# Attention with layer norm, then a gated selective scan with convolution

A Trainium2 kernel in raw Bass, and a series of changes to it. Each change is traced through the code, then its result is given.

`layer0` computes multi-head attention, projection and layer norm into `z_ext`, and `layer1` runs a selective scan with convolution and spectral mixing over it. `layer1` makes 32 iterations of 512 positions, each with 32 groups: `repeat_dt` and `repeat_u` spread per-channel rows into PSUM on the tensor engine, `decay` takes the exponential on the scalar engine, and `times_b` and the scan run on the vector engine. GpSimd multiplies the states by `c_rep`, `sum_states` sums them into `Y_BANK`, and `prepare` meanwhile builds the inputs of the next iteration through the two item banks. Many buffers are small rings or even/odd pairs, and order between engines inside the loop comes from counting semaphores such as `dt_rep`, `da_ready`, `u_rep`, `bu_ready` and `scanned`. `repeat_dt` runs `LEAD` groups ahead, so columns of an iteration past the last are also issued, and `tail` on each compute engine finishes the leftover work.

## The inputs

The reference program's inputs, by name, type and shape:

~~~text
x: float32 [4, 128, 64, 64]
L0_conv_Wq: float32 [128, 128]
L0_conv_bq: float32 [128]
L0_conv_Wk: float32 [128, 128]
L0_conv_bk: float32 [128]
L0_conv_Wv: float32 [128, 128]
L0_conv_bv: float32 [128]
L0_conv_Wo: float32 [128, 128]
L0_conv_bo: float32 [128]
L0_conv_gamma: float32 [128]
L0_conv_beta: float32 [128]
L1_conv_conv_spatial_w: float32 [128, 128, 3, 3]
L1_conv_conv_spatial_b: float32 [128]
L1_conv_conv_spectral_w: float32 [256, 256, 1, 1]
L1_conv_conv_spectral_b: float32 [256]
L1_conv_in_proj_w: float32 [512, 128]
L1_conv_conv1d_w: float32 [256, 1, 4]
L1_conv_conv1d_b: float32 [256]
L1_conv_x_proj_w: float32 [40, 256]
L1_conv_dt_proj_w: float32 [256, 8]
L1_conv_dt_proj_b: float32 [256]
L1_conv_A_log: float32 [256, 16]
L1_conv_D: float32 [256]
L1_conv_out_proj_w: float32 [128, 256]
~~~

## The kernel

This version passes the check below. Parts that the changes do not touch are left out, as marked.

~~~python
import numpy as np
import concourse.bass as bass
import concourse.mybir as mybir
from contextlib import ExitStack
F32, F32R = mybir.dt.float32, mybir.dt.float32r
ACT = mybir.ActivationFunctionType
ALU = mybir.AluOpType
AX = mybir.AxisListType
B, C, H, W = 4, 128, 64, 64
L = H * W
HEADS = 4
D = C // HEADS
SCALE = D ** -0.5
CH = 512
NCH = L // CH
NT = L // 128
PAIRS = NT // 2
QUADS = NT // 4
LN_EPS = 1e-5
LN_EXP = "natural_log_exp_and_others"
PARTS = 3 * D
SHIFT = PARTS + 2
# ... lines 23 to 32 left out
    def part(e, n):
        for s in sems[n::4]:
            e.sem_clear(s)
    with nc.Block() as block:
        @block.vector
        def _(dve):
            part(dve, 0)
        @block.scalar
        def _(act):
            part(act, 1)
        @block.tensor
        def _(pe):
            part(pe, 2)
        @block.gpsimd
        def _(pool):
            part(pool, 3)
def layer0(nc, x, w, z_ext, nb=B):
    qk_split = nc.dram_tensor("qk_split", [2, 2, C, L], F32, kind="Internal").ap()
    with ExitStack() as ctx:
        def sb(name, shape, dt=F32):
            return ctx.enter_context(nc.sbuf_tensor(name, shape, dt))
        names = []
        def sem(name):
            s = ctx.enter_context(nc.semaphore(name))
            names.append(s)
            return s
        ps = ctx.enter_context(nc.psum_tensor("ps", [128, 8, CH], F32))
# ... lines 60 to 80 left out
        def work(i):
            if i < 8:
                return exps[:, i // 2, CH * (i % 2):CH * (i % 2) + CH]
            i -= 8
            return split_buf[:, i // 4, i // 2 % 2, i % 2, :].bitcast(F32)
# ... lines 86 to 104 left out
            def _(pool):
                pool.memset(heads_out[:, 0, 0:W], 0.0).then_inc(zero_ready, 1)
                pool.memset(ones_d[:, :], 1.0)
                pool.memset(eps[:, :], LN_EPS)
                pool.memset(ones_c[:, :], 1.0 / C)
# ... lines 110 to 123 left out
        def load_split(sp, head, i, c0, c1, done):
            for n, part in enumerate(((0, 1, 0), (0, 0, 1))[i]):
                sp.dma_start((q_st, k_st)[i][D * n:D * n + D, head % 2, c0 * CH:c1 * CH].bitcast(F32),
                             qk_split[i, part, D * head:D * head + D, c0 * CH:c1 * CH]).then_inc(done, 16)
        def project(b):
            with nc.Block() as block:
# ... lines 130 to 138 left out
                    def load(c, r):
                        sp.wait_ge(x_used, c + 1)
                        sp.dma_start(xc(r), x[b, :, bass.ts(c, CH)]).then_inc(x_in[r], 16)
# ... lines 142 to 162 left out
                def _(pe):
                    with pe.Fori(0, NCH // 4) as k:
                        for n in range(4):
# ... lines 166 to 169 left out
                            for i in range(2):
                                nc.tensor.matmul(ps[:, 3 * r + i, :], w_sb[:, i, :], xc(n),
                                                 start=True, stop=True).then_inc(q_proj, 1)
                            for j in range(CH // 128):
                                last = nc.tensor.matmul(ps[:, 3 * r + 2, 128 * j:128 * j + 128],
# ... lines 175 to 221 left out
        def attend(h, nxt):
            MAX_BANK, EXP_BANK, OUT_BANK, DEN_BANK = 0, 3, 6, 7
# ... lines 224 to 232 left out
            def pair_sum(u):
                return split_buf[:, u // 4 % 2, u // 2 % 2, u % 2, :].bitcast(F32)
            def free_from(c, t):
                return c * NT + (t if t > 1 else t + 1)
            with nc.Block() as block:
# ... lines 238 to 246 left out
                    def preload():
                        if h is not None:
                            sp.wait_ge(sexp_ready, NCH * NT)
                        for i in range(2):
                            load_split(sp, nxt + 1, i, 0, 1, first_loaded)
# ... lines 252 to 254 left out
                    def store_den(c):
                        sp.wait_ge(den_read, c + 2)
                        row = c * 16 + 4 * h
                        sp.dma_start(denom[row:row + 4, :], den_parts[::D, :]).then_inc(den_stored, 16)
# ... lines 259 to 275 left out
                def _(pe):
                    def max_tile(c, r, t):
# ... lines 278 to 282 left out
                        nc.tensor.matmul(ps[:, MAX_BANK + t % 3, :], q_st[0:PARTS, nbuf, 128 * t:128 * t + 128],
                                         k_st[0:PARTS, nbuf, bass.ts(c, CH)], start=True, stop=True).then_inc(smax_ready, 1)
                    def exp_tile(c, t):
                        pe.wait_ge(exp_done, free_from(c, t))
                        nc.tensor.matmul(ps[:, EXP_BANK + t % 3, :], k_st[0:SHIFT, buf, 128 * t:128 * t + 128],
                                         q_st[0:SHIFT, buf, bass.ts(c, CH)], start=True, stop=True).then_inc(sexp_ready, 1)
                    def scores(c, r, v):
                        for t in range(4 * v, 4 * v + 4):
# ... lines 291 to 294 left out
                    def transpose_max():
                        pe.wait_ge(mneg_ready, 1)
                        nc.tensor.transpose(ps[0:NT, 0, 0:128], mneg[:, :], id_sb[:, :]).then_inc(mt_ready, 1)
# ... lines 298 to 329 left out
                def _(act):
# ... lines 331 to 334 left out
                    def read_out(c):
                        act.wait_ge(av_done, c * PAIRS + PAIRS + 4)
                        nc.scalar.copy(heads_out[:, h, bass.ts(c, CH)], ps[:, OUT_BANK, :]).then_inc(out_read, 1)
                    def part(c, r):
                        for t in range(NT):
# ... lines 340 to 344 left out
                            nc.scalar.activation(exps[:, u % 4, CH * half:CH * half + CH], ps[:, EXP_BANK + t % 3, :],
                                                 ACT.Exp, scale=SCALE).then_inc(exp_done, 1)
                            if t == 3 and (not isinstance(c, int) or c > 0):
                                read_out(c - 1)
# ... lines 349 to 367 left out
                def _(dve):
# ... lines 369 to 372 left out
                    def read_den(c):
                        dve.wait_ge(sum_used, c * PAIRS + PAIRS + 8)
                        dve.wait_ge(den_stored, c * 16 + 16)
                        nc.vector.tensor_copy(den_parts[:, :], ps[:, DEN_BANK, :]).then_inc(den_read, 1)
                    def part(c, r):
                        for t in range(NT):
                            if nxt is not None:
                                dve.wait_ge(smax_ready, c * NT + t + 1)
                                nc.vector.tensor_reduce(mpart[:, c, t:t + 1], ps[:, MAX_BANK + t % 3, :], AX.X, ALU.max).then_inc(smax_done, 1)
                            if t == 3 and h is not None and (not isinstance(c, int) or c > 0):
                                read_den(c - 1)
# ... lines 384 to 388 left out
                    if nxt is not None:
                        dve.wait_ge(smax_done, NCH * NT + 2)
                        nc.vector.tensor_reduce(mneg[:, :], mpart[:, :, :].rearrange("p c t -> p t c"), AX.X, ALU.max,
                                                negate=True).then_inc(mneg_ready, 1)
                        dve.wait_ge(mt_ready, 1)
                        nc.vector.tensor_copy(mrow[:, 0, :], ps[0:NT, 0, 0:128]).then_inc(mrow_hi, 1)
# ... lines 395 to 399 left out
        def take_v():
            with nc.Block() as block:
                @block.vector
                def _(dve):
                    nc.vector.tensor_copy(v_cur[:, :, :, :], v_next[:, :, :, :])
# ... lines 405 to 410 left out
        def finish(b):
            X_IN, RECIP, NORMED, Y, CENTRED, SQUARE, RSTD = range(7)
            buf = lambda what, r: work(2 * what + r)
            Z, SCALED = range(2)
            with nc.Block() as block:
# ... lines 416 to 429 left out
                def _(pe):
                    for step in range(NCH + 3):
                        c = step
                        if c < NCH:
                            if c:
                                pe.wait_ge(log_d, c)
                            nc.tensor.matmul(ps[:, 1, :], sel_d[:, c, :], denom[:, :], start=True, stop=True).then_inc(d_ready, 1)
                            pe.wait_ge(normed, c + 2)
                            for h in range(HEADS):
# ... lines 439 to 442 left out
                        if 0 <= c < NCH:
                            pe.wait_ge(normed, c + 3)
                            pe.wait_ge(y_ready, c + 1)
                            nc.tensor.matmul(ps[:, 2 + r, :], w_sb[:, 3, :], buf(NORMED, r), start=True, stop=True).then_inc(wo_ready, 1)
                        c, r = step - 2, step % 2
                        if 0 <= c < NCH:
                            pe.wait_ge(y_ready, c + 3)
                            pe.wait_ge(centred, c + 1)
                            nc.tensor.matmul(ps[:, 4 + r, :], ones_c[:, :], buf(Y, r), start=True, stop=True).then_inc(mean_ready, 1)
                        c, r = step - 3, (step - 3) % 2
                        if 0 <= c < NCH:
                            pe.wait_ge(squared, c + 1)
                            pe.wait_ge(rstd_ready, c + 1)
                            nc.tensor.matmul(ps[:, 6 + r, :], ones_c[:, :], buf(SQUARE, r), start=True, stop=True).then_inc(var_ready, 1)
                @block.scalar
                def _(act):
                    act.sem_inc(rstd_ready, 2)
                    nc.scalar.preload_act_table_set(LN_EXP)
                    def emit(step, par, stages):
                        if 0 in stages:
                            c, r = step, par
                            act.wait_ge(d_ready, c + 1)
                            act.wait_ge(normed, c + 1)
                            nc.scalar.activation(buf(RECIP, r), ps[:, 1, :], ACT.Ln).then_inc(log_d, 1)
                            act.wait_ge(log_d, c + 1)
                            nc.scalar.activation(buf(RECIP, r), buf(RECIP, r), ACT.Exp, scale=-1.0).then_inc(recip_d, 1)
                        if 2 in stages:
                            c, r = step - 2, par
                            act.wait_ge(centred, c + 3)
                            nc.scalar.activation(buf(SQUARE, r), buf(CENTRED, r), ACT.Square).then_inc(squared, 1)
                        if 3 in stages:
                            c, r = step - 3, (par - 3) % 2
                            act.wait_ge(var_ready, c + 1)
                            act.wait_ge(scaled, c + 1)
                            nc.scalar.activation(buf(RSTD, r), ps[:, 6 + r, :], ACT.Ln, bias=eps[:, 0:1]).then_inc(log_v, 1)
                            act.wait_ge(log_v, c + 1)
                            nc.scalar.activation(buf(RSTD, r), buf(RSTD, r), ACT.Exp, scale=-0.5).then_inc(rstd_ready, 1)
                        if 4 in stages:
                            c = step - 4
                            act.wait_ge(scaled, c + 3)
                            nc.scalar.activation(heads_out[:, Z, bass.ts(c, CH)], heads_out[:, SCALED, bass.ts(c, CH)], ACT.Identity,
                                                 bias=bias[:, 4:5], scale=bias[:, 3:4]).then_inc(z_ready, 1)
                    pipelined(act, NCH, 5, emit)
                @block.vector
                def _(dve):
# ... lines 488 to 490 left out
                    def emit(step, par, stages):
                        if 0 in stages:
                            c, r = step, par
                            dve.wait_ge(o_ready, c + 1)
                            dve.wait_ge(recip_d, c + 1)
                            nc.vector.tensor_tensor(buf(NORMED, r), ps[:, 0, :], buf(RECIP, r), ALU.mult).then_inc(normed, 1)
                        if 1 in stages:
                            c, r = step - 1, (par - 1) % 2
                            dve.wait_ge((x_even, x_odd)[r], (c - r) * 8 + 16)
                            dve.wait_ge(wo_ready, c + 1)
                            nc.vector.scalar_tensor_tensor(buf(Y, r), ps[:, 2 + r, :], bias[:, 2:3], buf(X_IN, r), ALU.add, ALU.add
                                                           ).then_inc(y_ready, 1)
                        if 2 in stages:
                            c, r = step - 2, par
                            dve.wait_ge(mean_ready, c + 1)
                            dve.wait_ge(scaled, c + 1)
                            nc.vector.tensor_tensor(buf(CENTRED, r), buf(Y, r), ps[:, 4 + r, :], ALU.subtract).then_inc(centred, 1)
                        if 3 in stages:
                            c, r = step - 3, (par - 3) % 2
                            dve.wait_ge(rstd_ready, c + 3)
                            nc.vector.tensor_tensor(heads_out[:, SCALED, bass.ts(c, CH)], buf(CENTRED, r), buf(RSTD, r), ALU.mult
                                                    ).then_inc(scaled, 1)
                    pipelined(dve, NCH, 4, emit)
            clear(nc, finish_sems)
        def batch(b, last):
            take_v()
            for h in range(HEADS):
                if h == HEADS - 1:
                    if not last:
                        project(b + 1)
                    attend(h, None if last else 0)
                else:
                    attend(h, h + 1)
            finish(b)
        project(0)
        attend(None, 0)
        if nb > 1:
            with nc.Fori(0, nb - 1) as b:
                batch(b, False)
        batch(nb - 1, True)
def denominators():
    m = np.zeros((128, NCH, HEADS, D), np.float32)
    for c in range(NCH):
        for h in range(HEADS):
            m[16 * c + 4 * h:16 * c + 4 * h + 4, c, h] = 1
    return m.reshape(128, NCH, 128)
ST = 16
GC = 128 // ST
INNER = 2 * C
LC = 512
STEPS = L // LC
ROWS = LC // W
HALO = (ROWS + 2) * W
GROUPS = INNER // GC
RANK = 8
def layer1(nc, z_ext, w, out, nb=B):
    NIT = nb * STEPS
    with ExitStack() as ctx:
        def sb(name, shape, dt=F32):
            return ctx.enter_context(nc.sbuf_tensor(name, shape, dt))
        names = []
        def sem(name):
            s = ctx.enter_context(nc.semaphore(name))
            names.append(s)
            return s
        ps = ctx.enter_context(nc.psum_tensor("ps1", [128, 8, CH], F32))
        DT_BANK, U_BANK, Y_BANK, O_BANK, ITEM_BANK = 0, 2, 4, 5, 6
        win = sb("win", [C, 2 * INNER])
        wtap = sb("wtap", [C, 4, INNER])
        wxd = sb("wxd", [128, 2, 128])
        wdt = sb("wdt", [128, INNER])
        sel_b = sb("sel_b", [128, 128])
        sel_c = sb("sel_c", [128, 128])
        sel_g = sb("sel_g", [128, 8, 128], F32R)
        sel_y = sb("sel_y", [128, 4, 32])
        wconv = sb("wconv", [C, 9, C])
        wspec = sb("wspec", [C, 4, C])
        wmix = sb("wmix", [C, 4, C])
        hilb = sb("hilb", [128, 128])
        wout = sb("wout", [128, 2, C])
        cols = sb("cols", [128, 9])
        a_neg = sb("a_neg", [128, GROUPS])
        carry = sb("carry", [128, STEPS + 1, GROUPS])
        row0 = sb("row0", [128, STEPS, W])
        hil0 = sb("hil0", [128, W])
        za = sb("za", [128, 2, HALO])
        zp = sb("zp", [128, 2, ROWS + 2, W + 2])
        zj = sb("zj", [128, 2, LC])
        xs = sb("xs", [128, 2, 2, LC])
        gz = sb("gz", [128, 2, 2, LC])
        s_dt = sb("s_dt", [128, 2, 4, LC], F32R)
        s_u = sb("s_u", [128, 2, 4, LC], F32R)
        b_rep = sb("b_rep", [128, 2, LC])
        c_rep = sb("c_rep", [128, 2, LC])
        g_t = sb("g_t", [128, 2, LC])
        o_sb = sb("o_sb", [128, 2, LC])
        stage_j = sb("stage_j", [128, ROWS, W])
        edt = sb("edt", [128, 2, LC])
        dt = sb("dt", [128, 2, LC])
        ux = sb("ux", [128, 2, LC])
        xd = sb("xd", [128, LC])
        yt = sb("yt", [128, 2, LC])
        NDA, NBU, NHH, NHC = 8, 4, 8, 8
        d_a = sb("d_a", [128, NDA, LC])
        b_u = sb("b_u", [128, NBU, LC])
        hh = sb("hh", [128, NHH, LC])
        hc = sb("hc", [128, NHC, LC])
        loaded, mixed, a_exp, carry_zero, row_zero, halved = [sem(n) for n in (
            "loaded1", "mixed", "a_exp", "carry_zero", "row_zero", "halved")]
        NLOAD = 15 * 16
        with nc.Block() as block:
            @block.sync
            def _(sp):
                for dst, src in (
                        (win[:, :], w["win"]), (xs[:, :, :, :].rearrange("p a b c -> p (a b c)")[:, 0:4 * INNER],
                                                w["taps"].rearrange("(o k) e -> o (k e)", o=1).to_broadcast([C, 4 * INNER])),
                        (wxd[:, :, :], w["wxd"]), (wdt[:, :], w["wdt"]), (sel_b[:, :], w["sel_b"]), (sel_c[:, :], w["sel_c"]),
                        (hh[:, 0:2, :].rearrange("p a b -> p (a b)"), w["sel_g"]), (sel_y[:, :, :], w["sel_y"]),
                        (wconv[:, :, :], w["wconv"]), (wspec[:, :, :], w["wspec"]), (hilb[:, :], w["hilb"]),
                        (hil0[:, :], w["hil0"].to_broadcast([128, W])), (wout[:, :, :], w["wout"]), (cols[:, :], w["cols"]),
                        (a_neg[:, :], w["a_log"])):
                    sp.dma_start(dst, src).then_inc(loaded, 16)
                sp.wait_ge(loaded, NLOAD)
            @block.gpsimd
            def _(pool):
                pool.memset(zp[:, :, :, :], 0.0)
                pool.memset(carry[:, :, :], 0.0)
                pool.memset(row0[:, :, :], 0.0).then_inc(row_zero, 1)
            @block.scalar
            def _(act):
                act.wait_ge(loaded, NLOAD)
                nc.scalar.activation(a_neg[:, :], a_neg[:, :], ACT.Exp).then_inc(a_exp, 1)
                act.wait_ge(a_exp, 1)
                nc.scalar.mul(a_neg[:, :], a_neg[:, :], -1.0)
            @block.vector
            def _(dve):
                dve.wait_ge(loaded, NLOAD)
                nc.vector.tensor_copy(sel_g[:, :, :].rearrange("p a b -> p (a b)"), hh[:, 0:2, :].rearrange("p a b -> p (a b)"))
                nc.vector.tensor_tensor(wtap[:, :, :],
                                        xs[:, :, :, :].rearrange("p a b c -> p (a b c)")[:, 0:4 * INNER].rearrange("p (k e) -> p k e", k=4),
                                        win[:, 0:INNER].rearrange("p (o e) -> p o e", o=1).to_broadcast([C, 4, INNER]), ALU.mult)
                RR, RI, IR, II = range(4)
                nc.vector.tensor_tensor(wmix[:, 0, :], wspec[:, RR, :], wspec[:, II, :], ALU.add)
                nc.vector.tensor_tensor(wmix[:, 1, :], wspec[:, RR, :], wspec[:, II, :], ALU.subtract)
                nc.vector.tensor_tensor(wmix[:, 2, :], wspec[:, IR, :], wspec[:, RI, :], ALU.subtract)
                nc.vector.tensor_tensor(wmix[:, 3, :], wspec[:, IR, :], wspec[:, RI, :], ALU.add).then_inc(mixed, 1)
                dve.wait_ge(mixed, 1)
                nc.vector.tensor_scalar_mul(wmix[:, :, :], wmix[:, :, :], 0.5).then_inc(halved, 1)
                dve.wait_ge(row_zero, 1)
                nc.vector.tensor_scalar(row0[:, 0, :], hil0[:, :], cols[:, 8:9], None, ALU.mult).then_inc(halved, 1)
                dve.wait_ge(halved, 2)
                nc.vector.tensor_tensor(wconv[:, 4, :], wconv[:, 4, :], wmix[:, 0, :], ALU.add)
                nc.vector.tensor_tensor(row0[:, 0, 0:1], row0[:, 0, 0:1], cols[:, 7:8], ALU.add)
        clear(nc, names)
        (z_in, flipped, item, item_read, sp_log, dt_sum, u_prod, hi_ready, lo_ready,
         dt_rep, u_rep, da_ready, bu_ready, scanned, kept, hc_ready, y_done, y_added, gated, z_used, o_ready, o_copied,
         o_full, o_even, o_odd) = [sem(x) for x in (
             "z_in", "flipped", "item", "item_read", "sp_log", "dt_sum", "u_prod",
             "hi_ready", "lo_ready", "dt_rep", "u_rep", "da_ready", "bu_ready", "scanned", "kept", "hc_ready", "y_done",
             "y_added", "gated", "z_used", "o_ready", "o_copied", "o_full", "o_even", "o_odd")]
        XS, XD, DT, BI, CI, GATE, GI, NITEM = 0, 2, 3, 5, 6, 7, 9, 10
        G = GROUPS
        LEAD = 4
        def ge(e, s, value):
            if not isinstance(value, int) or value > 0:
                e.wait_ge(s, value)
        def column(g):
            half, jj, i = g // 16, g // 4 % 4, g % 4
            return 2 * half + i // 2, jj + 4 * (i % 2)
        def steps(e, prepare, emit, tail):
            for g in range(G):
                prepare(0, 0, g)
            for it in range(2):
                emit(it, it)
            with e.Fori(1, NIT // 2) as k:
                for r in range(2):
                    emit(k * 2 + r, r)
            tail()
        with nc.Block() as block:
            @block.sync
            def _(sp):
                def load(j, p):
                    jw = j if isinstance(j, int) else j % NIT
                    b, lc = jw // STEPS, jw % STEPS
                    ge(sp, z_used, j - 1)
                    ge(sp, flipped, 2 * j)
                    sp.dma_start(za[:, p, :], z_ext[b, :, bass.ds(lc * LC, HALO)]).then_inc(z_in, 16)
                    sp.dma_start(zp[:, p, :, 1:W + 1], z_ext[b, :, bass.ds(lc * LC, HALO)].rearrange("c (h w) -> c h w", w=W)).then_inc(z_in, 16)
# ... lines 679 to 681 left out
                def store(j, p):
                    b, lc = j // STEPS, j % STEPS
                    sp.wait_ge(o_full, j + 1)
                    sp.dma_start(out[b, :, bass.ds(lc * LC, LC)], o_sb[:, p, :]).then_inc((o_even, o_odd)[p], 16)
# ... lines 686 to 699 left out
            def _(pe):
                def bank(n):
                    return ps[:, ITEM_BANK + n % 2, :]
                def begin(j, n):
                    ge(pe, item_read, j * NITEM + n - 1)
                def prepare(j, p, g):
                    if 1 <= g <= 7:
                        if g == 1:
                            pe.wait_ge(z_in, j * 64 + 64)
                        for n in (g - 1,) if g < 7 else (6, 7):
                            h, k = n // 4, n % 4
                            if k == 0:
                                begin(j, XS + h)
                            ins = nc.tensor.matmul(bank(XS + h), wtap[:, k, 128 * h:128 * h + 128],
                                                   za[:, p, W - 3 + k:W - 3 + k + LC], start=(k == 0), stop=(k == 3))
                            if k == 3:
                                ins.then_inc(item, 1)
                    elif g in (11, 12):
                        i = g - 11
                        if i == 0:
                            begin(j, XD)
                            pe.wait_ge(item_read, j * NITEM + XS + 2)
                        ins = nc.tensor.matmul(bank(XD), wxd[:, i, :], xs[:, p, i, :], start=(i == 0), stop=(i == 1))
                        if i == 1:
                            ins.then_inc(item, 1)
                    elif g in (15, 16):
                        n = DT + g - 15
                        begin(j, n)
                        pe.wait_ge(item_read, j * NITEM + XD + 1)
                        nc.tensor.matmul(bank(n), wdt[:, 128 * (g - 15):128 * (g - 15) + 128], xd[:, :], start=True, stop=True
                                         ).then_inc(item, 1)
                    elif g in (19, 20):
                        n = BI + g - 19
                        begin(j, n)
                        nc.tensor.matmul(bank(n), (sel_b, sel_c)[g - 19][:, :], xd[:, :], start=True, stop=True).then_inc(item, 1)
                    elif g in (22, 23):
                        n, h = GATE + g - 22, g - 22
                        begin(j, n)
                        nc.tensor.matmul(bank(n), win[:, INNER + 128 * h:INNER + 128 * h + 128], za[:, p, W:W + LC],
                                         start=True, stop=True).then_inc(item, 1)
                    elif g == 29:
                        begin(j, GI)
                        pe.wait_ge(flipped, j * 2 + 2)
                        for i in range(LC // 128):
                            o = bank(GI)[:, 128 * i:128 * i + 128]
                            nc.tensor.matmul(o, za[:, p, W + 128 * i:W + 128 * i + 128], wmix[:, 2, :], start=True, stop=False)
                            ins = nc.tensor.matmul(o, zj[:, p, 128 * i:128 * i + 128], wmix[:, 3, :], start=False, stop=True)
                        ins.then_inc(item, 1)
                def fill(it, p, n):
                    o = ps[:, O_BANK, :]
                    if n < 9:
                        if n == 0:
                            ge(pe, o_copied, it)
                        dy, dx = n // 3, n % 3
                        nc.tensor.matmul(o.rearrange("p (a b) -> p a b", b=W), wconv[:, n, :], zp[:, p, dy:dy + ROWS, dx:dx + W],
                                         start=(n == 0), stop=False)
                    else:
                        nc.tensor.matmul(o, wmix[:, 1, :], zj[:, p, :], start=False, stop=False).then_inc(z_used, 1)
                def fill_g(it, p):
                    for i in range(LC // 128):
                        nc.tensor.matmul(ps[:, O_BANK, 128 * i:128 * i + 128], g_t[:, p, 128 * i:128 * i + 128], hilb[:, :],
                                         start=False, stop=False)
                def sum_states(it, n):
                    pe.wait_ge(hc_ready, it * G + 4 * n + 4)
                    if n % 4 == 0:
                        ge(pe, y_added, it * 2 + n // 4)
                    for i in range(4):
                        ins = nc.tensor.matmul(ps[32 * i:32 * i + 32, Y_BANK, :], sel_y[:, n % 4, :], hc[:, (4 * n + i) % NHC, :],
                                               start=(n % 4 == 0), stop=(n % 4 == 3))
                    ins.then_inc(y_done, 1)
                def out_proj(it, i):
                    if i == 0:
                        pe.wait_ge(gated, it * 2 + 2)
                    ins = nc.tensor.matmul(ps[:, O_BANK, :], wout[:, i, :], yt[:, i, :], start=False, stop=(i == 1))
                    if i == 1:
                        ins.then_inc(o_ready, 1)
                def repeat_dt(it, p, g):
                    s, j = column(g)
                    if g == 0:
                        pe.wait_ge(lo_ready, it * 4 + 2)
                    ge(pe, da_ready, it * G + g - 1)
                    nc.tensor.matmul(ps[:, DT_BANK + g % 2, :], sel_g[:, j, :], s_dt[:, p, s, :], start=True, stop=True).then_inc(dt_rep, 1)
                def repeat_u(it, p, g):
                    s, j = column(g)
                    if g == 0:
                        pe.wait_ge(lo_ready, it * 4 + 4)
                    ge(pe, bu_ready, it * G + g - 1)
                    nc.tensor.matmul(ps[:, U_BANK + g % 2, :], sel_g[:, j, :], s_u[:, p, s, :], start=True, stop=True).then_inc(u_rep, 1)
                FILLS = (18, 21, 21, 24, 24, 25, 26, 27, 27, 28)
                def emit(it, p):
                    for g in range(G):
                        if isinstance(it, int) and it == g == 0:
                            for d in range(LEAD):
                                repeat_dt(it, p, d)
                        repeat_u(it, p, g)
                        prepare(it + 1, 1 - p, g)
                        if g in (0, 4) and not (isinstance(it, int) and it == 0):
                            sum_states(it - 1, 6 + g // 4)
                        if g in (13, 14) and not (isinstance(it, int) and it == 0):
                            out_proj(it - 1, g - 13)
                        for n in range(10):
                            if FILLS[n] == g:
                                fill(it, p, n)
                        if g == 30:
                            fill_g(it, p)
                        if g >= 8 and g % 4 == 0:
                            sum_states(it, g // 4 - 2)
                        if g + LEAD < G:
                            repeat_dt(it, p, g + LEAD)
                        else:
                            repeat_dt(it + 1, 1 - p, g + LEAD - G)
                def tail():
                    sum_states(NIT - 1, 6)
                    sum_states(NIT - 1, 7)
                    for i in range(2):
                        out_proj(NIT - 1, i)
                steps(pe, prepare, emit, tail)
            @block.scalar
            def _(act):
                def take(j, n):
                    act.wait_ge(item, j * NITEM + n + 1)
                    return ps[:, ITEM_BANK + n % 2, :]
                def silus(dst, j, n, bias):
                    for h in range(2):
                        nc.scalar.activation(dst[:, h, :], take(j, n + h), ACT.Silu, bias=bias(h)).then_inc(item_read, 1)
                    nc.scalar.preload_act_table_set(LN_EXP)
                def high(j, p, stack, src, part):
                    a = slice(64 * part, 64 * part + 64)
                    nc.scalar.copy(stack[a, p, part::2, :], src[a, :, :]).then_inc(hi_ready, 1)
                def prepare(j, p, g):
                    if g == 3:
                        act.wait_ge(z_in, j * 64 + 64)
                        zf = zj[:, p, :].rearrange("p (h w) -> p h w", w=W)
                        nc.scalar.copy(zf[:, :, 0:1], stage_j[:, ::-1, 0:1]).then_inc(flipped, 1)
                        nc.scalar.copy(zf[:, :, 1:W], stage_j[:, ::-1, W - 1:0:-1]).then_inc(flipped, 1)
                    elif g == 10:
                        ge(act, y_added, j * 2 - 2)
                        silus(xs[:, p, :, :], j, XS, lambda h: cols[:, h:h + 1])
                    elif g == 15:
                        nc.scalar.copy(xd[:, :], take(j, XD)).then_inc(item_read, 1)
                    elif g in (19, 20):
                        h = g - 19
                        if h == 0:
                            ge(act, lo_ready, j * 4)
                        nc.scalar.activation(dt[:, h, :], take(j, DT + h), ACT.Relu, bias=cols[:, 2 + h:3 + h])
                        nc.scalar.activation(edt[:, h, :], take(j, DT + h), ACT.Abs, bias=cols[:, 2 + h:3 + h]).then_inc(item_read, 1)
                    elif g == 21:
                        act.wait_ge(item_read, j * NITEM + DT + 2)
                        nc.scalar.activation(edt[:, :, :], edt[:, :, :], ACT.Exp, scale=-1.0).then_inc(sp_log, 1)
                    elif g == 22:
                        act.wait_ge(sp_log, j * 2 + 1)
                        nc.scalar.activation(edt[:, :, :], edt[:, :, :], ACT.Ln, bias=1.0).then_inc(sp_log, 1)
                    elif g in (23, 24):
                        nc.scalar.copy((b_rep, c_rep)[g - 23][:, p, :], take(j, BI + g - 23)).then_inc(item_read, 1)
                    elif g in (25, 26):
                        act.wait_ge(dt_sum, j + 1)
                        high(j, p, s_dt, dt, g - 25)
                    elif g in (27, 28):
                        act.wait_ge(u_prod, j + 1)
                        high(j, p, s_u, ux, g - 27)
                    elif g == 29:
                        ge(act, gated, j * 2 - 2)
                        silus(gz[:, p, :, :], j, GATE, lambda h: 0.0)
                    elif g == 31:
                        nc.scalar.copy(g_t[:, p, :], take(j, GI)).then_inc(item_read, 1)
                KEEP = 6
                def last_state(it, p, g):
                    act.wait_ge(scanned, it * G + g + 1)
                    s, j = column(g)
                    nc.scalar.copy(carry[:, it % STEPS + 1, s * 8 + j:s * 8 + j + 1],
                                   hh[:, g % NHH, LC - 1:LC]).then_inc(kept, 1)
                def decay(it, g):
                    s, j = column(g)
                    act.wait_ge(dt_rep, it * G + g + 1)
                    ge(act, scanned, it * G + g - NDA + 1)
                    nc.scalar.activation(d_a[:, g % NDA, :], ps[:, DT_BANK + g % 2, :], ACT.Exp,
                                         scale=a_neg[:, s * 8 + j:s * 8 + j + 1]).then_inc(da_ready, 1)
                def emit(it, p):
                    for g in range(G):
                        decay(it, g)
                        if g >= KEEP:
                            last_state(it, p, g - KEEP)
                        elif not (isinstance(it, int) and it == 0):
                            last_state(it - 1, 1 - p, G + g - KEEP)
                        prepare(it + 1, 1 - p, g)
                        if g == 17 and not (isinstance(it, int) and it == 0):
                            output(it - 1, 1 - p)
                def output(it, p):
                    act.wait_ge(o_ready, it + 1)
                    if not (isinstance(it, int) and it < 2):
                        act.wait_ge((o_even, o_odd)[p], (it - p) * 8)
                    nc.scalar.activation(o_sb[:, p, :], ps[:, O_BANK, :], ACT.Identity, bias=cols[:, 6:7]).then_inc(o_copied, 1)
                def tail():
                    for g in range(LEAD - 2):
                        decay(NIT, g)
                    for g in range(G - KEEP, G):
                        last_state(NIT - 1, 1, g)
                    output(NIT - 1, 1)
                nc.scalar.preload_act_table_set(LN_EXP)
                steps(act, prepare, emit, tail)
            @block.vector
            def _(dve):
                def low(j, p, stack, src, part, n):
                    a, b = slice(64 * part, 64 * part + 64), slice(64 - 64 * part, 128 - 64 * part)
                    dve.wait_ge(hi_ready, j * 4 + 2 * n + part + 1)
                    nc.vector.tensor_tensor(stack[b, p, part::2, :], src[a, :, :], stack[a, p, part::2, :].bitcast(F32), ALU.subtract
                                            ).then_inc(lo_ready, 1)
                def prepare(j, p, g):
                    if g == 20:
                        dve.wait_ge(sp_log, j * 2 + 2)
                        nc.vector.tensor_tensor(dt[:, :, :], dt[:, :, :], edt[:, :, :], ALU.add).then_inc(dt_sum, 1)
                    elif g == 21:
                        dve.wait_ge(dt_sum, j + 1)
                        nc.vector.tensor_tensor(ux[:, :, :], dt[:, :, :], xs[:, p, :, :], ALU.mult).then_inc(u_prod, 1)
                    elif g in (25, 26):
                        low(j, p, s_dt, dt, g - 25, 0)
                    elif g in (27, 28):
                        low(j, p, s_u, ux, g - 27, 1)
                def add_skip(it, p, half):
                    dve.wait_ge(y_done, it * 8 + 4 * half + 4)
                    ge(dve, o_ready, it)
                    nc.vector.scalar_tensor_tensor(yt[:, half, :], xs[:, p, half, :], cols[:, 4 + half:5 + half], ps[:, Y_BANK, :],
                                                   ALU.mult, ALU.add).then_inc(y_added, 1)
                def add_row(it, p):
                    dve.wait_ge(o_copied, it + 1)
                    nc.vector.tensor_tensor(o_sb[:, p, 0:W], o_sb[:, p, 0:W], row0[:, it % STEPS, :], ALU.add).then_inc(o_full, 1)
                def times_b(it, p, g):
                    dve.wait_ge(u_rep, it * G + g + 1)
                    if g == 0:
                        dve.wait_ge(item_read, it * NITEM + BI + 1)
                    ge(dve, scanned, it * G + g - NBU + 1)
                    nc.vector.tensor_tensor(b_u[:, g % NBU, :], ps[:, U_BANK + g % 2, :], b_rep[:, p, :], ALU.mult).then_inc(bu_ready, 1)
                def emit(it, p):
                    times_b(it, p, 0)
                    for g in range(G):
                        if g + 1 < G:
                            times_b(it, p, g + 1)
                        s, j = column(g)
                        dve.wait_ge(bu_ready, it * G + g + 1)
                        dve.wait_ge(da_ready, it * G + g + 1)
                        ge(dve, hc_ready, it * G + g - NHH + 1)
                        ge(dve, kept, it * G + g - NHH + 1)
                        nc.vector.tensor_tensor_scan(hh[:, g % NHH, :], d_a[:, g % NDA, :], b_u[:, g % NBU, :],
                                                     carry[:, it % STEPS, s * 8 + j:s * 8 + j + 1], ALU.mult, ALU.add).then_inc(scanned, 1)
                        prepare(it + 1, 1 - p, g)
                        if g == 21:
                            add_skip(it, p, 0)
                        if not (isinstance(it, int) and it == 0):
                            if g == 5:
                                add_skip(it - 1, 1 - p, 1)
                            if g == 16:
                                add_row(it - 1, 1 - p)
                def tail():
                    add_skip(NIT - 1, 1, 1)
                    add_row(NIT - 1, 1)
                steps(dve, prepare, emit, tail)
            @block.gpsimd
            def _(pool):
                def gate(it, p, half):
                    pool.wait_ge(y_added, it * 2 + half + 1)
                    pool.tensor_tensor(yt[:, half, :], yt[:, half, :], gz[:, p, half, :], ALU.mult).then_inc(gated, 1)
                def emit(it, p):
                    for g in range(G):
                        pool.wait_ge(scanned, it * G + g + 1)
                        if g == 0:
                            pool.wait_ge(item_read, it * NITEM + CI + 1)
                        ge(pool, y_done, it * 8 + (g - NHC) // 4 + 1)
                        pool.tensor_tensor(hc[:, g % NHC, :], hh[:, g % NHH, :], c_rep[:, p, :], ALU.mult).then_inc(hc_ready, 1)
                        if g == 22:
                            gate(it, p, 0)
                        if g == 6 and not (isinstance(it, int) and it == 0):
                            gate(it - 1, 1 - p, 1)
                def tail():
                    gate(NIT - 1, 1, 1)
                steps(pool, lambda j, p, g: None, emit, tail)
        clear(nc, names)
def hilbert():
    s = np.zeros(W)
    s[1:W // 2], s[W // 2 + 1:] = 1, -1
    return np.real(np.fft.ifft(1j * s[:, None] * np.fft.fft(np.eye(W), axis=0), axis=0))
# ... lines 980 to 1018 left out
def build(nc, x, l0, w, out):
    z_ext = nc.dram_tensor("z_ext", [B, C, L + 2 * W], F32, kind="Internal").ap()
    layer0(nc, x, l0, z_ext)
    layer1(nc, z_ext, w, out)
def kernel(**inputs):
# ... lines 1024 to 1034 left out
    aps = {n: nc.dram_tensor(n, v.shape, mybir.dt.from_np(v.dtype), kind="ExternalInput").ap() for n, v in arrays.items()}
    out = nc.dram_tensor("out", (B, C, L), F32, kind="ExternalOutput").ap()
# ... lines 1037 to 1040 left out
~~~

## The check

Each version is built for the chip and then run in the instruction-level simulator with its race detector on. The run must end, and the outputs must be finite and agree with the reference within bounds. A version can fail by a data race (a PSUM bank conflict among them), a semaphore race, a deadlock, NaN or inf, wrong values, a read of memory that it has not written, or a refusal by the build. The simulator fills memory that was never written with NaN and refuses most reads of bytes that still belong to an earlier tile.

## Change 1, to the kernel above

~~~diff
--- before.py
+++ after.py
@@ -554,7 +554,8 @@
             names.append(s)
             return s
         ps = ctx.enter_context(nc.psum_tensor("ps1", [128, 8, CH], F32))
-        DT_BANK, U_BANK, Y_BANK, O_BANK, ITEM_BANK = 0, 2, 4, 5, 6
+        DT_BANK, U_BANK, Y_BANK, O_BANK, ITEM_BANK = 0, 1, 4, 5, 6
+        NU = 3
         win = sb("win", [C, 2 * INNER])
         wtap = sb("wtap", [C, 4, INNER])
         wxd = sb("wxd", [128, 2, 128])
@@ -657,6 +658,9 @@
         def column(g):
             half, jj, i = g // 16, g // 4 % 4, g % 4
             return 2 * half + i // 2, jj + 4 * (i % 2)
+        def u_bank_free(it, g):
+            before = g - NU if g >= NU else max(k for k in range(G) if k % NU == g % NU) - G
+            return it * G + before + 1
         def steps(e, prepare, emit, tail):
             for g in range(G):
                 prepare(0, 0, g)
@@ -777,14 +781,14 @@
                     s, j = column(g)
                     if g == 0:
                         pe.wait_ge(lo_ready, it * 4 + 2)
-                    ge(pe, da_ready, it * G + g - 1)
-                    nc.tensor.matmul(ps[:, DT_BANK + g % 2, :], sel_g[:, j, :], s_dt[:, p, s, :], start=True, stop=True).then_inc(dt_rep, 1)
+                    ge(pe, da_ready, it * G + g)
+                    nc.tensor.matmul(ps[:, DT_BANK, :], sel_g[:, j, :], s_dt[:, p, s, :], start=True, stop=True).then_inc(dt_rep, 1)
                 def repeat_u(it, p, g):
                     s, j = column(g)
                     if g == 0:
                         pe.wait_ge(lo_ready, it * 4 + 4)
-                    ge(pe, bu_ready, it * G + g - 1)
-                    nc.tensor.matmul(ps[:, U_BANK + g % 2, :], sel_g[:, j, :], s_u[:, p, s, :], start=True, stop=True).then_inc(u_rep, 1)
+                    ge(pe, scanned, u_bank_free(it, g))
+                    nc.tensor.matmul(ps[:, U_BANK + g % NU, :], sel_g[:, j, :], s_u[:, p, s, :], start=True, stop=True).then_inc(u_rep, 1)
                 FILLS = (18, 21, 21, 24, 24, 25, 26, 27, 27, 28)
                 def emit(it, p):
                     for g in range(G):
@@ -872,7 +876,7 @@
                     s, j = column(g)
                     act.wait_ge(dt_rep, it * G + g + 1)
                     ge(act, scanned, it * G + g - NDA + 1)
-                    nc.scalar.activation(d_a[:, g % NDA, :], ps[:, DT_BANK + g % 2, :], ACT.Exp,
+                    nc.scalar.activation(d_a[:, g % NDA, :], ps[:, DT_BANK, :], ACT.Exp,
                                          scale=a_neg[:, s * 8 + j:s * 8 + j + 1]).then_inc(da_ready, 1)
                 def emit(it, p):
                     for g in range(G):
@@ -890,7 +894,7 @@
                         act.wait_ge((o_even, o_odd)[p], (it - p) * 8)
                     nc.scalar.activation(o_sb[:, p, :], ps[:, O_BANK, :], ACT.Identity, bias=cols[:, 6:7]).then_inc(o_copied, 1)
                 def tail():
-                    for g in range(LEAD - 2):
+                    for g in range(LEAD - 1):
                         decay(NIT, g)
                     for g in range(G - KEEP, G):
                         last_state(NIT - 1, 1, g)
@@ -927,8 +931,8 @@
                     dve.wait_ge(u_rep, it * G + g + 1)
                     if g == 0:
                         dve.wait_ge(item_read, it * NITEM + BI + 1)
-                    ge(dve, scanned, it * G + g - NBU + 1)
-                    nc.vector.tensor_tensor(b_u[:, g % NBU, :], ps[:, U_BANK + g % 2, :], b_rep[:, p, :], ALU.mult).then_inc(bu_ready, 1)
+                    bu = ps[:, U_BANK + g % NU, :]
+                    nc.vector.tensor_tensor(bu, bu, b_rep[:, p, :], ALU.mult).then_inc(bu_ready, 1)
                 def emit(it, p):
                     times_b(it, p, 0)
                     for g in range(G):
@@ -939,7 +943,7 @@
                         dve.wait_ge(da_ready, it * G + g + 1)
                         ge(dve, hc_ready, it * G + g - NHH + 1)
                         ge(dve, kept, it * G + g - NHH + 1)
-                        nc.vector.tensor_tensor_scan(hh[:, g % NHH, :], d_a[:, g % NDA, :], b_u[:, g % NBU, :],
+                        nc.vector.tensor_tensor_scan(hh[:, g % NHH, :], d_a[:, g % NDA, :], ps[:, U_BANK + g % NU, :],
                                                      carry[:, it % STEPS, s * 8 + j:s * 8 + j + 1], ALU.mult, ALU.add).then_inc(scanned, 1)
                         prepare(it + 1, 1 - p, g)
                         if g == 21:
~~~

In `layer1` the product made by `times_b` now overwrites one of three PSUM banks from `U_BANK` and the scan reads it there, the `DT_BANK` pair becomes one bank, and the tail calls `decay` once more. Two things are to be checked: whether every `da_ready` count `repeat_dt` awaits is reached without later tensor-engine work, and whether `u_bank_free` names the last scan of each bank across iterations.

With `NIT` and `G` both 32, the last `emit` issues `repeat_dt` for columns 0 to 3 of iteration 32, and `ge(pe, da_ready, it * G + g)` asks for 1024 to 1027. The loop's `decay` calls give 1024 and `range(LEAD - 1)` in `tail` gives three more; `decay(32, 2)` needs `dt_rep` 1027, whose matmul needs only 1026. Elsewhere step g waits for `decay` of g + 3, behind the scalar `prepare` of g + 2. The tightest item is `GI`, taken at 31 and issued at step 29, where `prepare` precedes `repeat_dt`.

From g = 3, `u_bank_free` returns it * 32 + g - 2, the count of scan g - 3. For g = 0, 1, 2 it picks groups 30, 31 and 29 of the previous iteration, the last with the same remainder by 3. Scan g - 3 sits behind `times_b` of g - 2, fed by an earlier `repeat_u`, so the wait is reachable. Each vector instruction takes one PSUM input, the limit on the PSUM page of the Trainium skill.

Verdict: it passes the check.

Result: the version passed the check.

## Change 2, to the kernel above

This one passes the check and is taken as given; a later change starts from it.

~~~diff
--- before.py
+++ after.py
@@ -554,7 +554,8 @@
             names.append(s)
             return s
         ps = ctx.enter_context(nc.psum_tensor("ps1", [128, 8, CH], F32))
-        DT_BANK, U_BANK, Y_BANK, O_BANK, ITEM_BANK = 0, 2, 4, 5, 6
+        DT_BANK, U_BANK, Y_BANK, O_BANK, ITEM_BANK = 0, 3, 4, 5, 6
+        ND = 3
         win = sb("win", [C, 2 * INNER])
         wtap = sb("wtap", [C, 4, INNER])
         wxd = sb("wxd", [128, 2, 128])
@@ -650,13 +651,16 @@
              "y_added", "gated", "z_used", "o_ready", "o_copied", "o_full", "o_even", "o_odd")]
         XS, XD, DT, BI, CI, GATE, GI, NITEM = 0, 2, 3, 5, 6, 7, 9, 10
         G = GROUPS
-        LEAD = 4
+        LEAD = 2
         def ge(e, s, value):
             if not isinstance(value, int) or value > 0:
                 e.wait_ge(s, value)
         def column(g):
             half, jj, i = g // 16, g // 4 % 4, g % 4
             return 2 * half + i // 2, jj + 4 * (i % 2)
+        def decay_bank_free(it, g):
+            before = g - ND if g >= ND else max(k for k in range(G) if k % ND == g % ND) - G
+            return it * G + before + 1
         def steps(e, prepare, emit, tail):
             for g in range(G):
                 prepare(0, 0, g)
@@ -777,21 +781,25 @@
                     s, j = column(g)
                     if g == 0:
                         pe.wait_ge(lo_ready, it * 4 + 2)
-                    ge(pe, da_ready, it * G + g - 1)
-                    nc.tensor.matmul(ps[:, DT_BANK + g % 2, :], sel_g[:, j, :], s_dt[:, p, s, :], start=True, stop=True).then_inc(dt_rep, 1)
+                    ge(pe, scanned, decay_bank_free(it, g))
+                    nc.tensor.matmul(ps[:, DT_BANK + g % ND, :], sel_g[:, j, :], s_dt[:, p, s, :], start=True, stop=True).then_inc(dt_rep, 1)
                 def repeat_u(it, p, g):
                     s, j = column(g)
                     if g == 0:
                         pe.wait_ge(lo_ready, it * 4 + 4)
-                    ge(pe, bu_ready, it * G + g - 1)
-                    nc.tensor.matmul(ps[:, U_BANK + g % 2, :], sel_g[:, j, :], s_u[:, p, s, :], start=True, stop=True).then_inc(u_rep, 1)
+                    ge(pe, bu_ready, it * G + g)
+                    nc.tensor.matmul(ps[:, U_BANK, :], sel_g[:, j, :], s_u[:, p, s, :], start=True, stop=True).then_inc(u_rep, 1)
                 FILLS = (18, 21, 21, 24, 24, 25, 26, 27, 27, 28)
                 def emit(it, p):
                     for g in range(G):
                         if isinstance(it, int) and it == g == 0:
                             for d in range(LEAD):
                                 repeat_dt(it, p, d)
-                        repeat_u(it, p, g)
+                            repeat_u(it, p, 0)
+                        if g + 1 < G:
+                            repeat_u(it, p, g + 1)
+                        else:
+                            repeat_u(it + 1, 1 - p, 0)
                         prepare(it + 1, 1 - p, g)
                         if g in (0, 4) and not (isinstance(it, int) and it == 0):
                             sum_states(it - 1, 6 + g // 4)
@@ -871,8 +879,8 @@
                 def decay(it, g):
                     s, j = column(g)
                     act.wait_ge(dt_rep, it * G + g + 1)
-                    ge(act, scanned, it * G + g - NDA + 1)
-                    nc.scalar.activation(d_a[:, g % NDA, :], ps[:, DT_BANK + g % 2, :], ACT.Exp,
+                    da = ps[:, DT_BANK + g % ND, :]
+                    nc.scalar.activation(da, da, ACT.Exp,
                                          scale=a_neg[:, s * 8 + j:s * 8 + j + 1]).then_inc(da_ready, 1)
                 def emit(it, p):
                     for g in range(G):
@@ -928,7 +936,7 @@
                     if g == 0:
                         dve.wait_ge(item_read, it * NITEM + BI + 1)
                     ge(dve, scanned, it * G + g - NBU + 1)
-                    nc.vector.tensor_tensor(b_u[:, g % NBU, :], ps[:, U_BANK + g % 2, :], b_rep[:, p, :], ALU.mult).then_inc(bu_ready, 1)
+                    nc.vector.tensor_tensor(b_u[:, g % NBU, :], ps[:, U_BANK, :], b_rep[:, p, :], ALU.mult).then_inc(bu_ready, 1)
                 def emit(it, p):
                     times_b(it, p, 0)
                     for g in range(G):
@@ -939,7 +947,7 @@
                         dve.wait_ge(da_ready, it * G + g + 1)
                         ge(dve, hc_ready, it * G + g - NHH + 1)
                         ge(dve, kept, it * G + g - NHH + 1)
-                        nc.vector.tensor_tensor_scan(hh[:, g % NHH, :], d_a[:, g % NDA, :], b_u[:, g % NBU, :],
+                        nc.vector.tensor_tensor_scan(hh[:, g % NHH, :], ps[:, DT_BANK + g % ND, :], b_u[:, g % NBU, :],
                                                      carry[:, it % STEPS, s * 8 + j:s * 8 + j + 1], ALU.mult, ALU.add).then_inc(scanned, 1)
                         prepare(it + 1, 1 - p, g)
                         if g == 21:
~~~

## Change 3, on top of change 1

This one passes the check and is taken as given; a later change starts from it.

~~~diff
--- before.py
+++ after.py
@@ -591,9 +591,8 @@
         ux = sb("ux", [128, 2, LC])
         xd = sb("xd", [128, LC])
         yt = sb("yt", [128, 2, LC])
-        NDA, NBU, NHH, NHC = 8, 4, 8, 8
+        NDA, NHH, NHC = 8, 8, 8
         d_a = sb("d_a", [128, NDA, LC])
-        b_u = sb("b_u", [128, NBU, LC])
         hh = sb("hh", [128, NHH, LC])
         hc = sb("hc", [128, NHC, LC])
         loaded, mixed, a_exp, carry_zero, row_zero, halved = [sem(n) for n in (
~~~

## Change 4, on top of change 2

This one passes the check and is taken as given; a later change starts from it.

~~~diff
--- before.py
+++ after.py
@@ -591,8 +591,7 @@
         ux = sb("ux", [128, 2, LC])
         xd = sb("xd", [128, LC])
         yt = sb("yt", [128, 2, LC])
-        NDA, NBU, NHH, NHC = 8, 4, 8, 8
-        d_a = sb("d_a", [128, NDA, LC])
+        NBU, NHH, NHC = 4, 8, 8
         b_u = sb("b_u", [128, NBU, LC])
         hh = sb("hh", [128, NHH, LC])
         hc = sb("hc", [128, NHC, LC])
~~~

## Change 5, on top of change 4

~~~diff
--- before.py
+++ after.py
@@ -650,7 +650,7 @@
              "y_added", "gated", "z_used", "o_ready", "o_copied", "o_full", "o_even", "o_odd")]
         XS, XD, DT, BI, CI, GATE, GI, NITEM = 0, 2, 3, 5, 6, 7, 9, 10
         G = GROUPS
-        LEAD = 2
+        LEAD = 4
         def ge(e, s, value):
             if not isinstance(value, int) or value > 0:
                 e.wait_ge(s, value)
~~~

`LEAD` goes from 2 to 4, so `repeat_dt` is issued four groups ahead and the tail runs `decay` for two more columns. Two things are to be checked: whether the `decay` calls in `tail` have their `dt_rep` counts, and whether the `scanned` count that each `repeat_dt` awaits can be reached from `repeat_u` matmuls issued before it.

In `tail`, `range(LEAD - 2)` now gives `decay(32, 0)` and `decay(32, 1)`, which await `dt_rep` 1025 and 1026. The tensor engine's program calls for 4 + 1024 = 1028 `repeat_dt` matmuls, so by count these calls are served.

At `it == g == 0` the loop `for d in range(LEAD)` issues `repeat_dt(it, p, d)` for d = 0 to 3, ahead of `repeat_u(it, p, 0)`. For d = 0, 1, 2 `decay_bank_free` gives -1, 0 and -2, which `ge` drops. For d = 3 it gives 1: scan 0 must have read bank 0. Scan 0 stands behind `times_b(it, p, 0)`, which waits for `u_rep` 1, and only `repeat_u` of group 0 brings that.

That matmul is queued behind the blocked one, and the TensorE page of the Trainium skill keeps matmuls in program order. `scanned` stays 0, so `repeat_dt` stays blocked, so `u_rep` stays 0. The scalar engine makes three `decay` calls and then waits for `dt_rep` 4. The circle closes before the first scan.

Verdict: it deadlocks.

Result: the version deadlocked.

~~~text
DeadlockException: Deadlock detected!
simulate(): machine quiescent with 27 timeline(s) still parked — deadlock:
  core 0 I-22774: parked on SemWait { wait: SyncWait { sync_type: semaphore, id: 184, ant_name: Some("z_used"), wait_mode: sem_ge_imm, wait_value: Some(1), wait_reg: None }, receive_overhead_ns: 0 }
  core 0 I-22967: parked on DeviceAcquire { device: Engine { engine: PE, component: WAIT_STAGE }, role: OTHER, parts: DeviceParts { mask: 65535, mode: 0 } }
  core 0 I-22967: parked on SemWait { wait: SyncWait { sync_type: semaphore, id: 178, ant_name: Some("scanned"), wait_mode: sem_ge_imm, wait_value: Some(1), wait_reg: None }, receive_overhead_ns: 29 }
  core 0 I-22969: parked on DeviceAcquire { device: Engine { engine: PE, component: WAIT_STAGE }, role: OTHER, parts: DeviceParts { mask: 65535, mode: 0 } }
[cut]
~~~

## Change 6, to the kernel above

~~~diff
--- before.py
+++ after.py
@@ -872,7 +872,7 @@
                     s, j = column(g)
                     act.wait_ge(dt_rep, it * G + g + 1)
                     ge(act, scanned, it * G + g - NDA + 1)
-                    nc.scalar.activation(d_a[:, g % NDA, :], ps[:, DT_BANK + g % 2, :], ACT.Exp,
+                    nc.scalar.activation(d_a[:, g % NDA, :], ps[:, DT_BANK, :], ACT.Exp,
                                          scale=a_neg[:, s * 8 + j:s * 8 + j + 1]).then_inc(da_ready, 1)
                 def emit(it, p):
                     for g in range(G):
~~~

`decay` now reads its input from bank `DT_BANK` for every group, in place of `DT_BANK + g % 2`. Two things are to be checked: whether the bank that `decay` reads is the one `repeat_dt` filled for the same `g`, and whether the `dt_rep` and `da_ready` waits keep `repeat_dt` from writing that bank during the read.

`repeat_dt` still writes `ps[:, DT_BANK + g % 2, :]`: groups 0 and 2 go to bank 0 and group 1 to bank 1. `decay` of group 1 waits for `dt_rep` 2 and then reads bank 0, which holds group 0 or group 2. Every odd group would take another group's values.

At the start of iteration 0 the tensor engine issues `repeat_dt` for groups 0 to 3. Group 2 waits on `ge(pe, da_ready, it * G + g - 1)`, a count of 1, which `decay` of group 0 brings. `decay` of group 1 raises `da_ready` to 2, and the matmul of group 2 does not ask for that. `dt_rep` is already 2 without group 2, so the scalar engine may be reading bank 0 for group 1 while the tensor engine writes all 128 partitions of it.

The wait suits two alternating banks and leaves one read of a shared bank uncovered. This collision comes at the third `repeat_dt`, long before the wrong values could be compared.

Verdict: it fails with a data race.

Result: the version failed with a data race.

~~~text
PsumBankConflict: PSUM bank conflict (core 0): PE WRITE(ps1) and the earlier Activation READ(ps1) both use PSUM bank 0, partitions 0-31, and nothing orders them: the earlier instruction is Activation instruction #4504 and engine PE is only synchronized with Activation instructions through #4503. Two engines may not access one 2048-byte PSUM bank within the same 32-partition quadrant at the same time, reads included and whether or not their bytes overlap (here partitions 0-127 on Activation and 0-127 on PE): the bank is one single-ported RAM per partition and the hardware does not arbitrate. On trn2 the NEFF runs to completion and NRT reports TRAINIUM_NC_ERROR_TYPE_PSUM_COLLISION (NRT_EXEC_COMPLETED_WITH_ERR, code 1004), a colliding read can return corrupted data and a colliding Activation or DVE write is mostly dropped; measured for every pairing of a PE write, an Activation read or write and a DVE read or write in one block, clean across quadrants and across banks. Order the two with a semaphore wait, or put them on different banks. (neuron-cc's scheduler fences such pairs, in a pass concourse does not run; Tile serializes the accesses to each PSUM bank.)
[cut]
~~~

## Change 7, on top of change 3

~~~diff
--- before.py
+++ after.py
@@ -893,7 +893,7 @@
                         act.wait_ge((o_even, o_odd)[p], (it - p) * 8)
                     nc.scalar.activation(o_sb[:, p, :], ps[:, O_BANK, :], ACT.Identity, bias=cols[:, 6:7]).then_inc(o_copied, 1)
                 def tail():
-                    for g in range(LEAD - 1):
+                    for g in range(LEAD - 2):
                         decay(NIT, g)
                     for g in range(G - KEEP, G):
                         last_state(NIT - 1, 1, g)
~~~

The scalar engine's `tail` calls `decay` for `LEAD - 2` columns of iteration `NIT` in place of `LEAD - 1`. Two things are to be checked: whether `da_ready` still reaches the highest count awaited by the `repeat_dt` calls issued for iteration `NIT`, and whether each remaining `decay` call finds its `dt_rep` and `scanned` counts reached.

`NIT` and `G` are 32. In the last `emit`, steps 28 to 31 issue `repeat_dt` for columns 0 to 3 of iteration 32, and `ge(pe, da_ready, it * G + g)` asks for 1024, 1025, 1026 and 1027. The loop's `decay` calls raise `da_ready` to 1024, and `range(LEAD - 2)` adds two, making 1026. After them `tail` has only `last_state` and `output`, so 1027 is never made and the matmul of column 3 stays blocked.

The two remaining calls are served: they await `dt_rep` 1025 and 1026, whose matmuls need `da_ready` 1024 and 1025, and `scanned` 1017 and 1018, scans 24 and 25 of the last iteration.

Behind the blocked matmul stand `sum_states(NIT - 1, 6)` and `sum_states(NIT - 1, 7)`. `y_done` stops at 31 * 8 + 6 = 254, while `add_skip(NIT - 1, 1, 1)` waits for 256. `gate(NIT - 1, 1, 1)` lacks its `y_added`, `out_proj(NIT - 1, i)` is never issued, and `output(NIT - 1, 1)` waits for an `o_ready` of 32 that cannot come.

Verdict: it deadlocks.

Result: the version deadlocked.

~~~text
DeadlockException: Deadlock detected!
simulate(): machine quiescent with 8 timeline(s) still parked — deadlock:
  The program has branches, so an instruction said to be still to come may never run.
  Core 0: PE is stuck at I-24114 (Matmult, kernel.py:784): da_ready (Sem176) is 1026 and must be >= 1027. Everything found on this core that adds to it has run; ACT I-25644 (Activation, kernel.py:878) is the last in program order.
  Core 0: SP is stuck at I-22919 (DMACopy, kernel.py:688): o_full (Sem187) is 31 and must be >= 32. DVE I-27264 (TensorTensor, kernel.py:928) would add 1, but comes 2 instructions after I-27261, where DVE is stuck.
[cut]
~~~

## Change 8, to the kernel above

~~~diff
--- before.py
+++ after.py
@@ -554,7 +554,8 @@
             names.append(s)
             return s
         ps = ctx.enter_context(nc.psum_tensor("ps1", [128, 8, CH], F32))
-        DT_BANK, U_BANK, Y_BANK, O_BANK, ITEM_BANK = 0, 2, 4, 5, 6
+        DT_BANK, U_BANK, Y_BANK, O_BANK, ITEM_BANK = 0, 1, 4, 5, 6
+        NU = 3
         win = sb("win", [C, 2 * INNER])
         wtap = sb("wtap", [C, 4, INNER])
         wxd = sb("wxd", [128, 2, 128])
~~~

`U_BANK` moves from 2 to 1 and a constant `NU = 3` is added, with the functions that address the banks left as they are. Two things are to be checked: whether the banks at `U_BANK + g % 2` are apart from those at `DT_BANK + g % 2`, and whether `repeat_u` and `times_b` need nothing from `NU` to agree on a bank.

`repeat_dt` writes and `decay` reads `ps[:, DT_BANK + g % 2, :]`, banks 0 and 1. With `U_BANK` at 1, `U_BANK + g % 2` gives banks 1 and 2, so odd groups of the first pair share bank 1 with even groups of the second.

At the start of iteration 0 the tensor engine issues `repeat_dt` for groups 0 to 3 and then `repeat_u` for group 0. Group 3 leaves its result in bank 1 and brings `dt_rep` to 4; `decay` of group 3 waits for that 4 and reads bank 1. `repeat_u` of group 0 writes bank 1 after `lo_ready` 4, and its `bu_ready` count of -1 is dropped by `ge`. The latest `da_ready` asked for before it is 2, by `repeat_dt` of group 3, so `decay` of group 3 is not covered.

`repeat_u` and `times_b` share one bank expression without `NU`, so they agree with each other for every g. Bank 1 is nevertheless written by the tensor engine with nothing ordering that write against the scalar read.

Verdict: it fails with a data race.

Result: the version failed with a data race.

~~~text
PsumBankConflict: PSUM bank conflict (core 0): Activation READ(ps1) and the earlier PE WRITE(ps1) both use PSUM bank 1, partitions 0-31, and nothing orders them: the earlier instruction is PE instruction #14829 and engine Activation is only synchronized with PE instructions through #14828. Two engines may not access one 2048-byte PSUM bank within the same 32-partition quadrant at the same time, reads included and whether or not their bytes overlap (here partitions 0-127 on PE and 0-127 on Activation): the bank is one single-ported RAM per partition and the hardware does not arbitrate. On trn2 the NEFF runs to completion and NRT reports TRAINIUM_NC_ERROR_TYPE_PSUM_COLLISION (NRT_EXEC_COMPLETED_WITH_ERR, code 1004), a colliding read can return corrupted data and a colliding Activation or DVE write is mostly dropped; measured for every pairing of a PE write, an Activation read or write and a DVE read or write in one block, clean across quadrants and across banks. Order the two with a semaphore wait, or put them on different banks. (neuron-cc's scheduler fences such pairs, in a pass concourse does not run; Tile serializes the accesses to each PSUM bank.)
[cut]
~~~

## Change 9, to the kernel above

~~~diff
--- before.py
+++ after.py
@@ -928,7 +928,7 @@
                     if g == 0:
                         dve.wait_ge(item_read, it * NITEM + BI + 1)
                     ge(dve, scanned, it * G + g - NBU + 1)
-                    nc.vector.tensor_tensor(b_u[:, g % NBU, :], ps[:, U_BANK + g % 2, :], b_rep[:, p, :], ALU.mult).then_inc(bu_ready, 1)
+                    nc.vector.tensor_tensor(b_u[:, g % NBU, :], ps[:, U_BANK, :], b_rep[:, p, :], ALU.mult).then_inc(bu_ready, 1)
                 def emit(it, p):
                     times_b(it, p, 0)
                     for g in range(G):
~~~

`times_b` now reads its PSUM input from bank `U_BANK` for every group, in place of `U_BANK + g % 2`. Two things are to be checked: whether the `u_rep` and `bu_ready` waits keep `repeat_u` from writing that bank during the read, and whether the bank that `times_b` reads is the one `repeat_u` filled for the same `g`.

`repeat_u` writes `ps[:, U_BANK + g % 2, :]`: groups 0 and 2 go to bank 2 and group 1 to bank 3. `times_b` now reads bank 2 for every group. In iteration 0, `times_b` of group 1 waits for `u_rep` 2 and reads bank 2, raising `bu_ready` to 2 when it is done. `repeat_u` of group 2 waits on `ge(pe, bu_ready, it * G + g - 1)`, a count of 1, which `times_b` of group 0 brings. The `repeat_dt` calls between them wait on `da_ready`, a count of the scalar engine. Nothing makes the tensor engine wait for the vector read by group 1, so its write of bank 2 can meet that read on all 128 partitions.

For the second place, group 1 was filled into bank 3, while `times_b` of group 1 reads what group 0 or group 2 left in bank 2. Odd groups would scan another group's product. That shows only when outputs are compared, whereas the collision in bank 2 comes already at the third `repeat_u`.

Verdict: it fails with a data race.

Result: the version failed with a data race.

~~~text
PsumBankConflict: PSUM bank conflict (core 0): PE WRITE(ps1) and the earlier DVE READ(ps1) both use PSUM bank 2, partitions 0-31, and nothing orders them: the earlier instruction is DVE instruction #4588 and engine PE is only synchronized with DVE instructions through #4587. Two engines may not access one 2048-byte PSUM bank within the same 32-partition quadrant at the same time, reads included and whether or not their bytes overlap (here partitions 0-127 on DVE and 0-127 on PE): the bank is one single-ported RAM per partition and the hardware does not arbitrate. On trn2 the NEFF runs to completion and NRT reports TRAINIUM_NC_ERROR_TYPE_PSUM_COLLISION (NRT_EXEC_COMPLETED_WITH_ERR, code 1004), a colliding read can return corrupted data and a colliding Activation or DVE write is mostly dropped; measured for every pairing of a PE write, an Activation read or write and a DVE read or write in one block, clean across quadrants and across banks. Order the two with a semaphore wait, or put them on different banks. (neuron-cc's scheduler fences such pairs, in a pass concourse does not run; Tile serializes the accesses to each PSUM bank.)
[cut]
~~~
